# A change to a kernel

A Trainium2 kernel in raw Bass. Each change is traced through the code before it is run; then its result is given, and at the end why.

## The inputs

From the reference program:

~~~python
kernel_name = 'mk_sandwich_d2_jaxref_r8_7d4318'
~~~

The reference program's inputs, by name, type and shape:

~~~text
L0_attn_hidden_states: float32 [4, 256, 512]
L0_attn_W_in: float32 [2048, 512]
L0_attn_conv_w: float32 [1024, 4]
L0_attn_conv_b: float32 [1024]
L0_attn_W_x: float32 [64, 1024]
L0_attn_W_dt: float32 [1024, 32]
L0_attn_b_dt: float32 [1024]
L0_attn_A_log: float32 [1024, 16]
L0_attn_D: float32 [1024]
L0_attn_W_out: float32 [512, 1024]
L0_ffn_gate_w: int32 [1376, 512]
L0_ffn_gate_s: float32 [1376]
L0_ffn_up_w: int32 [1376, 512]
L0_ffn_up_s: float32 [1376]
L0_ffn_down_w: int32 [512, 1376]
L0_ffn_down_s: float32 [512]
L1_attn_Wq: float32 [4096, 512]
L1_attn_Wkr: float32 [512, 512]
L1_attn_Wdk: float32 [512, 512]
L1_attn_Wupk: float32 [512, 512]
L1_attn_Wupv: float32 [1024, 512]
L1_attn_Wo: float32 [512, 4096]
L1_ffn_w1: float32 [1792, 512]
L1_ffn_mean_w1: float32 [1792, 512]
L1_ffn_w2: float32 [512, 1792]
L1_ffn_mean_w2: float32 [512, 1792]
L1_ffn_w3: float32 [1792, 512]
L1_ffn_mean_w3: float32 [1792, 512]
~~~

## The kernel

This version passes the check below. Parts that the changes do not touch are left out, as marked.

~~~python
import numpy as np
import concourse.bass as bass
from concourse import mybir
F32 = mybir.dt.float32
F32R = mybir.dt.float32r
I32 = mybir.dt.int32
ALU = mybir.AluOpType
ACT = mybir.ActivationFunctionType
AX_X = mybir.AxisListType.X
P = 128
BATCH, SEQ, DM = 4, 256, 512
TOK = BATCH * SEQ
TT = TOK // P
KM = DM // P
HALF = 512
D_IN, N_ST, K_CONV, RANK = 1024, 16, 4, 32
KI = D_IN // P
NX = RANK + 2 * N_ST
# ... lines 19 to 21 left out
HEADS, GROUPS, HD = 32, 8, 128
HPG = HEADS // GROUPS
QT = SEQ // P
# ... lines 25 to 38 left out
KB = 1024
class Places:
    def __init__(self, nc, tag, start, end):
        self.nc, self.tag, self.at, self.end = nc, tag, start, end
# ... lines 43 to 48 left out
class Stretches:
    def __init__(self, nc, *stretches):
        self.places = [Places(nc, f"stretch{i}", a, b) for i, (a, b) in enumerate(stretches)]
    def __call__(self, name, shape, dt=F32):
        size = int(np.prod(shape[1:])) * 4
        for p in self.places:
            if p.at + size <= p.end:
                return p(name, shape, dt)
        raise ValueError(f"no room for {name}")
# ... lines 58 to 66 left out
def at_least(eng, sem, value):
    if isinstance(value, int) and value <= 0:
        return
    eng.wait_ge(sem, value)
# ... lines 71 to 82 left out
def f32(ap):
    return ap.bitcast(F32)
# ... lines 85 to 88 left out
def load_inputs(nc, M, x_in, consts):
    signals = Signals(nc)
    loaded = signals("inputs_loaded")
    made = signals("small_consts_made")
    with nc.Block() as block:
# ... lines 94 to 102 left out
        def _(pool):
            nc.gpsimd.memset(M.half[:, :], -0.5).then_inc(made, 1)
            nc.gpsimd.memset(M.ones[:, :], 1.0).then_inc(made, 1)
# ... lines 106 to 112 stand in the diff
    split_w, split_wl = sem("w_hi"), sem("w_lo")
    gated, h_hi, h_lo = sem("hidden_gated"), sem("hidden_hi"), sem("hidden_lo")
    h_first = sem("hidden_first")
    next_in, next_hi, next_lo = sem("next_weights_in"), sem("next_weights_hi"), sem("next_weights_lo")
    y_ready, scaled = sem("y_ready"), sem("y_scaled")
# ... lines 118 to 122 left out
    ahead_in, x_in = sem("ahead_in"), [sem(f"x_in{i}") for i in range(len(x_loads))]
    transposed, x_hi, x_lo, stored = sem("transposed"), sem("x_hi"), sem("x_lo"), sem("stored")
    if proj:
        if halves is None:
# ... lines 127 to 134 stand in the diff
    xn = [place(f"xn{i}", [P, DM]) for i in range(2)]
    ident = M.const[:, C_ID:C_ID + P]
    ps_y = [M.ps[:, 2 * i + 1, :] for i in range(2)]
# ... lines 138 to 143 stand in the diff
        return ps_y[s]
    def x_of(t):
        return M.x[:, t, :]
    with nc.Block() as block:
        @block.sync
        def _(sp):
            for i, (_, dst, src) in enumerate(x_loads):
                sp.dma_start(dst, src).then_inc(x_in[i], 16)
            for i, (dst, src) in enumerate(ahead):
                sp.dma_start(dst, src).then_inc(next_in if i < len(next_split) else ahead_in, 16)
            for t in range(TT if store else 0):
                sp.wait_ge(x_new, t + 1)
                sp.dma_start(last_out[t * P:(t + 1) * P, :], M.x[:, t, :]).then_inc(stored, 16)
            if store:
                sp.wait_ge(stored, 16 * TT)
            if ahead:
                at_least(sp, next_in, 16 * len(next_split))
                sp.wait_ge(ahead_in, 16 * (len(ahead) - len(next_split)))
        @block.tensor
        def _(pe):
            def next_product(i):
                bank, split, hi, lo = next_products[i]
                pe.wait_ge(next_hi, split + 1)
                pe.wait_ge(next_lo, split + 1)
                at_least(pe, x_lo, TT // 2)
                for k in range(KM):
                    for j, (w, x) in enumerate(((hi, M.xh), (hi, M.xl), (lo, M.xh))):
                        nc.tensor.matmul(M.ps[:, bank, :], w(k), x[:, k, 0:HALF], start=(k == 0 and j == 0),
                                         stop=(k == KM - 1 and j == 2))
            def transposes(t, s):
                at_least(pe, xn_ready, t + 1)
                at_least(pe, x_lo, t - 1)
                for c in range(KM):
# ... lines 177 to 183 stand in the diff
                            pe.wait_ge(h_hi, 1)
                        nc.tensor.matmul(ps_y[s], hh[s][:, k, :], wh[k], start=(k == 0), stop=False)
                    for k in range(K):
                        nc.tensor.matmul(ps_y[s], hh[s][:, k, :], wl[k], start=False, stop=False)
                    pe.wait_ge(h_lo, 1)
                    for k in range(K):
# ... lines 190 to 200 stand in the diff
                        nc.tensor.matmul(ps_y[s], hh[s][:, k, :], wl[k], start=False, stop=False)
                        mm = nc.tensor.matmul(ps_y[s], hl[s][:, k, :], wh[k], start=False, stop=(k == K - 1))
                    mm.then_inc(y_ready, 1)
                if next_products and TT <= t < TT + 2:
# ... lines 205 to 208 left out
                step(t, t % 2)
            for i in range(2, len(next_products)):
                next_product(i)
# ... lines 212 to 218 stand in the diff
                    src = hg[s][:, :, :]
                nc.scalar.activation(hh[s][:, :, :], src, ACT.Copy).then_inc(h_hi, 1)
            def x_high(t, s):
                at_least(act, transposed, t + 1)
                nc.scalar.activation(M.xh[:, :, cols(t, P)], ps_t[s].rearrange("p (c q) -> p c q", c=KM), ACT.Copy).then_inc(x_hi, 1)
# ... lines 224 to 227 left out
            def x_norm(t, s):
                act.wait_ge(x_shift, t + 1)
                at_least(act, transposed, t - 1)
# ... lines 231 to 237 stand in the diff
                if proj and not store and 0 <= t - 1 < TT:
                    x_norm(t - 1, 1 - s)
                if proj and t < TT:
                    y_norm(t, s)
                if 0 <= t - 2 < len(next_split):
# ... lines 243 to 249 stand in the diff
                hidden_hi(0, 0)
                for k in range(K):
                    nc.scalar.activation(wh[k], w_raw[:, k, :], ACT.Copy).then_inc(split_w, 1)
# ... lines 253 to 255 left out
        def _(pool):
            def gating(t, s):
                if gate is not None and t < TT:
                    at_least(pool, h_lo, t - 1)
                    nc.gpsimd.tensor_tensor(hg[s][:, :, :], hidden(t, s), gate(t, s),
# ... lines 261 to 268 stand in the diff
                nc.gpsimd.tensor_tensor(small[:, s, out:out + 1], small[:, s, col:col + 1], M.half[:, :],
                                        ALU.pow).then_inc(done, 1)
            to_new = 0 if proj or norm_only else 1
            def step(t, s):
                if not norm_only and t < TT:
                    rstd(y_var, y_rstd, 9, t, s, 8)
                if proj and t + 2 < TT:
                    hidden_low(t + 2, s)
                if not store and 0 <= t - to_new < TT:
# ... lines 278 to 284 stand in the diff
                    hidden_low(0, 0)
                else:
                    pool.wait_ge(h_lo, 1)
# ... lines 288 to 292 left out
        def _(dve):
            def x_norm(t, s):
                at_least(dve, x_rstd, t + 1)
                at_least(dve, transposed, t - 1)
                nc.vector.tensor_scalar(xn[s][:, :], x_of(t), small[:, s, 22:23], small[:, s, 25:26],
                                        ALU.subtract, ALU.mult).then_inc(xn_ready, 1)
            def x_low(t, s):
                dve.wait_ge(x_hi, t + 1)
                nc.vector.tensor_tensor(M.xl[:, :, cols(t, P)], ps_t[s].rearrange("p (c q) -> p c q", c=KM),
# ... lines 302 to 308 stand in the diff
                    at_least(dve, scaled, t + 1)
                nc.vector.bn_stats(small[:, s, 0:6], y).then_inc(y_stats, 1)
                at_least(dve, y_stats, t + 1)
# ... lines 312 to 327 left out
            def residual(t, s):
                at_least(dve, y_rstd, t + 1)
                at_least(dve, x_new, t)
                nc.vector.tensor_scalar(tmp[:, :], y_of(t, s), small[:, s, 6:7], small[:, s, 9:10],
                                        ALU.subtract, ALU.mult).then_inc(y_normed, 1)
# ... lines 333 to 348 left out
            def step_proj(t):
# ... lines 350 to 360 left out
                if 0 <= t - 3 < len(next_split):
                    raw, hi, lo = next_split[t - 3]
                    dve.wait_ge(next_hi, t - 2)
                    nc.vector.tensor_tensor(lo, raw, f32(hi), ALU.subtract).then_inc(next_lo, 1)
            def step(t):
                if not norm_only and t < TT:
                    y_moments_of(t, t % 2)
                if not (store or norm_only) and 0 <= t - to_norm < TT:
                    x_norm(t - to_norm, (t - to_norm) % 2)
                if 0 <= t - to_new < TT:
                    if not norm_only:
                        residual(t - to_new, (t - to_new) % 2)
                    if not store:
                        x_moments_of(t - to_new, (t - to_new) % 2)
                if norm_only and 0 <= t - to_norm < TT:
# ... lines 376 to 382 stand in the diff
                for k in range(K):
                    dve.wait_ge(split_w, k + 1)
                    nc.vector.tensor_tensor(wl[k], w_raw[:, k, :], f32(wh[k]), ALU.subtract).then_inc(split_wl, 1)
            for t in range(TT + max(to_norm, to_low)):
                if proj:
                    step_proj(t)
                else:
# ... lines 390 to 396 stand in the diff
    w_diff, w_sign, w_full, w_hi, w_lo = (sem("w_diff"), sem("w_sign"), sem("w_full"),
# ... lines 398 to 404 stand in the diff
    done = 0 if begun is None else 2
    if begun is None:
        wh = [place(f"wh{i}", [P, 2, KM, P], F32R) for i in range(2)]
        wl = [place(f"wl{i}", [P, 2, KM, P], F32R) for i in range(2)]
    else:
        wh, wl = begun
    mid = [place(f"mid{i}", [P, TOK]) for i in range(2 if kind != "diff" else 1)]
    if kind == "diff":
        full = [place(f"full{i}", [P, RC]) for i in range(2)]
    if diff is not None:
        DC = DIFF_COLS // N_SUMS
        at, held = place.at, F * DM * 4
        dw = [place("dw0", [P, 3, DC])]
        dm = [place("dm0", [P, 3, DC])]
        next_wh = Places(nc, f"{tag}_next", at, at + held)("wh", [P, F, DM], F32R)
        place.at = at + held
        dw.append(place("dw1", [P, 3, DC]))
        dm.append(place("dm1", [P, 3, DC]))
        next_raw, next_wl = next_w
        M.next_halves = [next_wh[:, k, :] for k in range(F)], [next_wl[:, k, :] for k in range(F)]
        M.next_range = at, at + held
# ... lines 426 to 430 left out
    ps = [[M.ps[:, 4 * s + 2 * a:4 * s + 2 * a + 2, :].rearrange("p a c -> p (a c)") for a in range(2)] for s in range(2)]
    with nc.Block() as block:
        @block.sync
        def _(sp):
            def step(f, s):
                if done == 0:
                    at_least(sp, w_full if kind == "diff" else w_lo, f - 1)
                    if not (isinstance(f, int) and f < 2):
                        sp.dma_start(raw[s][:, :], raw_dram[:, cols(f, RC)]).then_inc(raw_in[s], 16)
                        if kind == "diff":
                            sp.dma_start(base[s][:, :], base_dram[:, cols(f, RC)]).then_inc(raw_in[s], 16)
                elif exists(f + 2, F):
                    at_least(sp, w_lo, f + 1 - done)
                    sp.dma_start(raw[s][:, :], raw_dram[:, cols(f + 2, RC)]).then_inc(raw_in[s], 16)
                if diff is not None and exists(f, N_SUMS):
                    at_least(sp, d_abs, f * 3 - 3)
# ... lines 447 to 452 stand in the diff
            if ahead:
                sp.wait_ge(ahead_in, 16 * len(ahead))
            if diff is not None:
                sp.wait_ge(d_abs, 3 * N_SUMS)
        @block.tensor
        def _(pe):
            def step(f, s):
# ... lines 460 to 463 left out
                first = 1 if isinstance(f, int) and f < done else 0
                for a in range(2):
                    for k in range(KM):
                        for w, x in ((wh, M.xh), (wh, M.xl), (wl, M.xh)):
# ... lines 468 to 475 left out
        def _(act):
            def prepare(f, s):
                if kind == "diff":
# ... lines 479 to 482 left out
                else:
                    at_least(act, raw_in[s], (f - s) * 8)
                    src = raw[s][:, 0:WC]
                at_least(act, prod, 2 * (f - 1))
                nc.scalar.activation(flat(wh[s]), src, ACT.Copy).then_inc(w_hi, 1)
            def differences(f, s):
                for a in range(3):
                    at_least(act, d_sub, 3 * f + a + 1)
                    nc.scalar.activation(dw[s][:, a, :], dw[s][:, a, :], ACT.Abs,
                                         accum_out=diff["sums"][:, a, bass.ds(f, 1)]).then_inc(d_abs, 1)
# ... lines 493 to 498 stand in the diff
                if exists(f + 1, F) and not (isinstance(f, int) and f + 1 < done):
                    prepare(f + 1, 1 - s)
                if diff is not None and exists(f, N_SUMS) and done == 0:
                    differences(f, s)
                if diff is not None and isinstance(f, int) and f >= 7 and done == 0:
                    next_highs(f)
                if kind == "ssm":
                    at_least(act, prod, 2 * f + 1)
                    at_least(act, first_done, f - 1)
                    nc.scalar.activation(mid[s][:, :], ps[s][0], ACT.Identity, bias=M.vec[:, bass.ds(f + V_CB, 1)],
                                         scale=M.vec[:, bass.ds(f * K_CONV + V_CW + K_CONV - 1, 1)]).then_inc(tap, 1)
                    at_least(act, prod, 2 * f + 2)
                    nc.scalar.activation(gate[:, :, cols(f, SEQ)], by_batch(ps[s][1]),
# ... lines 512 to 515 left out
                else:
# ... lines 517 to 519 left out
                    sc = scales[0][:, bass.ds(f, 1)] if kind == "int" else 1.0
                    nc.scalar.activation(m[:, :], ps[s][0], ACT.Silu, scale=sc).then_inc(first_done, 1)
# ... lines 522 to 530 left out
        def _(pool):
            def lows(f, s):
# ... lines 533 to 536 left out
                nc.gpsimd.tensor_tensor(flat(wl[s]), src, f32(flat(wh[s])), ALU.subtract).then_inc(w_lo, 1)
            def difference(f, s):
                at_least(pool, raw_in[s], (f - s) * 16)
                at_least(pool, w_lo, f - 1)
                nc.gpsimd.tensor_tensor(full[s][:, :], raw[s][:, :], base[s][:, :], ALU.subtract).then_inc(w_diff, 1)
            def step(f, s):
# ... lines 543 to 546 left out
                if diff is not None and exists(f, N_SUMS):
                    at_least(pool, d_in[s], (f - s) * 48 + 96)
                    for a in range(3):
                        nc.gpsimd.tensor_tensor(dw[s][:, a, :], dw[s][:, a, :], dm[s][:, a, :], ALU.subtract).then_inc(d_sub, 1)
# ... lines 551 to 556 left out
        def _(dve):
            def int_lows(f, s):
                at_least(dve, w_hi, f + 1 - done)
                nc.vector.tensor_tensor(flat(wl[s]), raw[s][:, :], f32(flat(wh[s])), ALU.subtract).then_inc(w_lo, 1)
# ... lines 561 to 567 left out
            def step(f, s):
                if kind == "int" and exists(f + 1, F) and not (isinstance(f, int) and f + 1 < done):
                    int_lows(f + 1, 1 - s)
                if diff is not None and isinstance(f, int) and f >= 7:
                    for k in rows_at[f]:
                        dve.wait_ge(next_hi, k + 1)
                        nc.vector.tensor_tensor(next_wl[:, k, :], next_raw[:, k, :], f32(next_wh[:, k, :]), ALU.subtract).then_inc(next_lo, 1)
# ... lines 575 to 584 left out
                else:
                    at_least(dve, prod, 2 * f + 2)
                    at_least(dve, first_done, f + 1)
                    sc = scales[1][:, bass.ds(f, 1)] if kind == "int" else 1.0
                    nc.vector.scalar_tensor_tensor(hidden[:, bass.ds(f, 1), :].rearrange("p a c -> p (a c)"), ps[s][1],
                                                   sc, mid[s % len(mid)][:, :], ALU.mult, ALU.mult).then_inc(second_done, 1)
            if kind == "diff":
# ... lines 592 to 594 left out
            paired_steps(dve, F, step, tail=tail)
            if kind != "ssm":
                dve.wait_ge(second_done, F)
# ... lines 598 to 604 stand in the diff
    NT = NC * PAIRS
    OWN_AT = (1, 4)
    BANK, DECAY = (0, 1, 2, 3, 0, 4, 2, 3, 1, 4, 0, 3, 2, 4), (0, 1, 2, 0, 1, 2, 0, 1, 2, 3, 0, 1, 2, 3)
    CW = NC * SEQ
# ... lines 609 to 614 stand in the diff
    inflow_pool, inflow_pe, decayed, scanned = sem("inflow_pool"), sem("inflow_pe"), sem("decayed"), sem("scanned")
    decayed_first, y_copied, y_back = sem("decayed_first"), sem("y_copied"), sem("y_back")
    weighted, weighted_pool = sem("weighted"), sem("weighted_pool")
    summed, summed_pool, finished, skip_ready = sem("summed"), sem("summed_pool"), sem("finished"), sem("skip_ready")
    gated = sem("gated")
# ... lines 620 to 629 left out
    raw, sq, ssm = par("raw", [NX, TOK]), par("sq", [NX, TOK]), par("ssm", [P, TOK])
# ... lines 631 to 640 left out
    halves = [slice(h * HALF, (h + 1) * HALF) for h in range(2)]
# ... lines 642 to 666 left out
    def scans_by(s, p):
        return s * (PAIRS + 1) + p + 2
# ... lines 669 to 678 left out
    with nc.Block() as block:
        @block.sync
        def _(sp):
            def rows(b, dst, n, k):
                return dst, bc_dram[b:b + 1, n:n + k, :].broadcast_to((P, k, SEQ))
            def load(b):
                sp.wait_ge(inflow_pool, b * KI)
                sp.dma_start(*rows(b, bm[:, :, :], 0, NC)).then_inc(b_in, 16)
                for h in range(SLOTS):
                    sp.wait_ge(weighted_pool, b * KI * SLOTS - 2 + h)
                    sp.dma_start(*rows(b, cm[:, 4 * h:4 * h + 4, :], N_ST + 4 * h, 4)).then_inc(c_in[h], 16)
                    if h < OWN:
                        sp.wait_ge(weighted, b * KI * OWN - 1 + h)
                        n = 4 * SLOTS + NC * h
                        sp.dma_start(*rows(b, cm[:, n:n + NC, :], N_ST + n, NC)).then_inc(c_own_in[h], 16)
            sp.wait_ge(normed, 2)
            for b in range(BATCH):
                sp.dma_start(bc_dram[b, :, :], ssm[RANK:NX, b * SEQ:(b + 1) * SEQ]).then_inc(stored, 16)
            sp.wait_ge(stored, 16 * BATCH)
            sp.dma_start(bm[:, :, :], bc_dram[0:1, 0:NC, :].broadcast_to((P, NC, SEQ))).then_inc(bm_in, 16)
            sp.dma_start(cm[:, :, :], bc_dram[0:1, N_ST:2 * N_ST, :].broadcast_to((P, N_ST, SEQ))).then_inc(cm_in, 16)
            for b in range(1, BATCH):
                load(b)
            sp.wait_ge(scanned, (BATCH - 1) * KI * (PAIRS + 1))
            sp.wait_ge(u_ready, (BATCH - 1) * KI + 1)
            sp.dma_start(w_next[:, :, :], w_next_dram).then_inc(w_in, 16)
            sp.wait_ge(w_in, 16)
        @block.gpsimd
        def _(pool):
# ... lines 708 to 717 left out
            def gating(s):
                pool.wait_ge(finished, s + 1)
                nc.gpsimd.tensor_tensor(flat_x[:, cols(s, SEQ)], flat_x[:, cols(s, SEQ)], flat_gate[:, cols(s, SEQ)],
                                        ALU.mult).then_inc(gated, 1)
            def weigh(s, r, h, b):
# ... lines 723 to 726 left out
                pool.wait_ge(scanned, scans_by(s, (0, 3, 6)[h]))
# ... lines 728 to 758 left out
            pool.wait_ge(gated, TILES)
        @block.scalar
        def _(act):
            def keep(s):
                act.wait_ge(summed_pool, (s + 1) * SLOTS)
                at_least(act, y_back, s)
                nc.scalar.activation(y_kept, ps_y, ACT.Copy).then_inc(y_copied, 1)
            def finish(s):
                act.wait_ge(y_back, s + 1)
                nc.scalar.activation(flat_x[:, cols(s, SEQ)], ps_back, ACT.Copy).then_inc(finished, 1)
            def turn(s, r):
                act.wait_ge(u_flipped, s + 1)
                nc.scalar.activation(ut[r], ps_u, ACT.Copy).then_inc(u_turned, 1)
# ... lines 772 to 828 left out
            def root(h):
                act.wait_ge(eps_added, h + 1)
                nc.scalar.activation(sq[:, halves[h]], sq[:, halves[h]], ACT.Sqrt).then_inc(rooted, 1)
            nc.scalar.activation(M.vec[:, V_AL:V_D], M.vec[:, V_AL:V_D], ACT.Exp).then_inc(a_exp, 1)
            for h in range(2):
                act.wait_ge(raw_ready, h + 1)
                nc.scalar.activation(sq[:, halves[h]], ps_x[:, halves[h]], ACT.Square).then_inc(squared, 1)
                nc.scalar.activation(raw[:, halves[h]], ps_x[:, halves[h]], ACT.Copy).then_inc(kept, 1)
# ... lines 837 to 843 left out
            for i in range(KI, PIECES):
                if i == KI + 2:
                    act.wait_ge(b_flipped, 1)
                    nc.scalar.activation(b_turned[:, :].rearrange("p (i n) -> p i n", n=NT), ps_b[:, :, B_OWN:B_OWN + NT],
                                         ACT.Copy).then_inc(b_kept, 1)
# ... lines 849 to 853 left out
            for i, f in enumerate(LOG_ORDER):
# ... lines 855 to 860 left out
            turn(0, 0)
            act.wait_ge(dt_done, KI)
            decay_start(0)
# ... lines 864 to 871 stand in the diff
                dve.wait_ge(inflow_pool, s + 1)
                dve.wait_ge(decayed_first, s + 1)
                nc.vector.tensor_tensor_scan(half_slot(r, 0), decay_first, half_slot(r, 0), 0.0, ALU.mult, ALU.add).then_inc(scanned, 1)
            def recur(s, r, p):
# ... lines 876 to 882 left out
                nc.vector.tensor_tensor_scan(out, decay_of(r, p), state_of(r, p), 0.0, ALU.mult, ALU.add).then_inc(scanned, 1)
# ... lines 884 to 886 left out
            def weigh(s, r, i):
                dve.wait_ge(scanned, scans_by(s, OWN_AT[i]))
# ... lines 889 to 912 left out
            def mean_eps(h):
                dve.wait_ge(mean_ready, h + 1)
                nc.vector.tensor_scalar(sq[:, halves[h]], ps_m[:, halves[h]], RMS_EPS, None, ALU.add).then_inc(eps_added, 1)
            def normalise(h):
                dve.wait_ge(rooted, h + 1)
                nc.vector.reciprocal(sq[:, halves[h]], sq[:, halves[h]]).then_inc(inverse, 1)
                dve.wait_ge(inverse, h + 1)
                dve.wait_ge(kept, h + 1)
                nc.vector.tensor_tensor(ssm[0:NX, halves[h]], raw[:, halves[h]], sq[:, halves[h]], ALU.mult).then_inc(normed, 1)
# ... lines 922 to 932 left out
            for i, f in enumerate(LOG_ORDER):
# ... lines 934 to 937 left out
            dve.wait_ge(cm_in, 16)
            for d in [decay_first] + decay:
# ... lines 940 to 945 stand in the diff
                pe.wait_ge(u_ready, s + 1)
                at_least(pe, u_turned, s)
                at_least(pe, finished, s - 2)
                for t in range(QT):
                    mm = nc.tensor.transpose(ps_u[:, t * P:(t + 1) * P], u[r][:, t * P:(t + 1) * P], ident)
                mm.then_inc(u_flipped, 1)
            def inflow(s, r, p, b):
# ... lines 953 to 958 left out
                else:
                    at_least(pe, scanned, scans_by(s0, p0))
# ... lines 961 to 983 left out
            def back(s):
                pe.wait_ge(y_copied, s + 1)
                at_least(pe, finished, s)
                pe.wait_ge(u_turned, min(s + 3, TILES) if isinstance(s, int) else s + 3)
                for t in range(QT):
                    mm = nc.tensor.transpose(ps_back[:, t * P:(t + 1) * P], y_kept[:, t * P:(t + 1) * P], ident)
                mm.then_inc(y_back, 1)
# ... lines 991 to 1017 left out
            def mean(h):
                pe.wait_ge(squared, h + 1)
                nc.tensor.matmul(ps_m[:, halves[h]], block_mean[:, :], sq[:, halves[h]], start=True, stop=True).then_inc(mean_ready, 1)
# ... lines 1021 to 1029 left out
            for i in range(PIECES):
# ... lines 1031 to 1041 left out
                nc.tensor.matmul(ps_dt[i % 4], wdt[:, f * P:(f + 1) * P], ssm[:, halves[h]], start=True, stop=True).then_inc(pre, 1)
            pe.wait_ge(b_kept, 1)
            flip(0, 0)
            pe.wait_ge(diag_first, QT)
            inflow(0, 0, 0, 0)
            inflow(0, 0, 1, 0)
            pe.wait_ge(dt_done, KI)
# ... lines 1049 to 1056 stand in the diff
    sem = lambda n: signals(f"kv_{n}")
    R = ROPE_HALF
    NF, VC = 3 * KM, GROUPS * HD
    BUFS = 4
# ... lines 1061 to 1064 left out
    RING = 3
# ... lines 1066 to 1073 left out
    split = len(items) - RING
# ... lines 1075 to 1077 left out
    ps = [M.ps[:, 2 * s:2 * s + 2, :].rearrange("p a c -> p (a c)") for s in range(BUFS)]
# ... lines 1079 to 1084 left out
    with nc.Block() as block:
        @block.sync
        def _(sp):
# ... lines 1088 to 1093 left out
            sp.wait_ge(w_lo, split)
# ... lines 1095 to 1098 left out
        def _(pe):
# ... lines 1100 to 1115 left out
            nc.tensor.matmul(M.ps[:, 7, 0:3], M.ones[:, :], M.row_sums[:, :], start=True, stop=True).then_inc(total, 1)
# ... lines 1117 to 1131 left out
            pe.wait_ge(w_lo, split)
# ... lines 1133 to 1143 left out
        def _(act):
            def high(it):
# ... lines 1146 to 1150 left out
                nc.scalar.activation(hi, src, ACT.Copy).then_inc(w_hi, 1)
            def evacuate(f):
                act.wait_ge(prod, f + 1)
                src = ps[f % BUFS]
                if f >= NF:
                    if f == NF + TT // 2:
                        act.wait_ge(rotated, 4 * KM)
                    nc.scalar.activation(V[:, f - NF, :], src, ACT.Copy).then_inc(v_kept, 1)
                elif kinds[f] == "latent":
                    nc.scalar.activation(ch[:, f, :], src, ACT.Copy).then_inc(c_hi, 1)
                elif kinds[f] == "rotated":
                    j = (f - KM) // 2
                    at_least(act, rotated, 4 * (j - 1))
                    for q in range(4):
                        o = (q ^ 1) * R
                        nc.scalar.activation(turned[j % 2][q * R:(q + 1) * R, :], src[o:o + R, :], ACT.Copy).then_inc(turned_done, 1)
                else:
                    j = (f - KM) // 2
                    nc.scalar.activation(K[R:2 * R, 2 * j, :], src[0:R, :], ACT.Copy)
                    nc.scalar.activation(K[3 * R:4 * R, 2 * j, :], src[R:2 * R, :], ACT.Copy).then_inc(plain_act, 1)
# ... lines 1171 to 1228 left out
def attention_mlp_phase(nc, M, place, raw, wqh, wql, K, V, acc, wq, wo, w_mlp, b_mlp, hidden, down, mid,
                        mw_raw, mw_base, mwh, mwl, xn, down_halves):
    signals = Signals(nc)
    sem = lambda n: signals(f"att_{n}")
# ... lines 1233 to 1250 left out
    prod, gated, kept = sem("mlp_products"), sem("mlp_gated"), sem("mlp_hidden_kept")
# ... lines 1252 to 1298 left out
    with nc.Block() as block:
# ... lines 1300 to 1476 left out
        def _(act):
# ... lines 1478 to 1541 left out
            def gate(f):
# ... lines 1543 to 1695 left out
        def _(dve):
# ... lines 1697 to 1773 left out
            def down_low(k):
# ... lines 1775 to 1869 left out
def program(nc, D, out, stop_after=None, taps=None):
    M = type("Memory", (), {})()
    M.ps = nc.alloc_psum_tensor("psum", [P, 8, HALF], F32)
    base = (nc.sbuf_base + 31) // 32 * 32
    end = nc.sbuf_usable_end // 32 * 32
    resident = Places(nc, "res", base, base + 6 * KB)
    M.const = resident("const", [P, C_END])
    M.ones = resident("ones", [P, P])
    M.half = resident("half", [P, 1])
    M.diff_sums = resident("diff_sums", [P, 3, N_SUMS])
    M.row_sums = resident("row_sums", [P, 3])
    M.coeff = resident("coeff", [P, 3])
    z = resident.at
    at = lambda tag, kb: Places(nc, tag, z + kb * KB, end)
    M.x = at("tok", 0)("x", [P, TT, DM])
    opnd = at("opnd", 16)
    M.xh, M.xl = opnd("xh", [P, KM, TOK], F32R), opnd("xl", [P, KM, TOK], F32R)
    M.scratch32 = at("scratch", 16)("s", [P, 8 * TOK])
    mamba = at("ssm", 48)
    x_conv = mamba("x_conv", [P, BATCH, KI * SEQ])
    gate = mamba("gate", [P, BATCH, KI * SEQ])
    dt = mamba("dt", [P, BATCH, KI * SEQ])
    M.vec = mamba("vec", [P, V_END])
    free = (mamba.at - z + KB - 1) // KB
    par = at("par", free)
    wx, wdt, block_mean = par("wx", [P, KI, NX]), par("wdt", [P, D_IN]), par("block_mean", [NX, NX])
    ssm_in = at("in", free + 8)
    in_raw = [ssm_in(f"raw{i}", [P, 2 * KM * P]) for i in range(2)]
    w_res = at("w_out", 116)("w", [P, KI, DM])
    scan_places = at("scan", free + 19)
    bm, cm = scan_places("bm", [P, 2, SEQ]), scan_places("cm", [P, N_ST, SEQ])
    b_turned = scan_places("b_turned", [P, TT * (N_ST - 2)])
    diag = scan_places("diag", [P, QT, N_ST - 2, P]), at("diag_odd", free)("diag", [P, QT, N_ST - 2, P])
    more_decay = [at("decays", free + 15 + 2 * i)(f"decay{i}", [P, HALF]) for i in range(2)]
    top = 190
    gu = at("gu", top)
    gu_raw = [gu(f"raw{i}", [P, 2 * KM * P], I32) for i in range(2)]
    sc = [gu("gate_s", [P, F0]), gu("up_s", [P, F0])]
    kv = Places(nc, "kvr", end - 12 * KB, end)
    kv_raw = [kv(f"raw{i}", [P, GROUPS * HD]) for i in range(3)]
    query = at("query", 176)
    wq_raw, wqh, wql = query("raw", [P, KM * HPG * HD]), query("wqh", [P, KM, HPG * HD], F32R), query("wql", [P, KM, HPG * HD], F32R)
    RC = (2 * KM * P + DM)
    def step_weights(buffers, dram, width):
        return [(b[:, 0:width], dram[:, i * width:(i + 1) * width]) for i, b in enumerate(buffers)]
    load_inputs(nc, M, D["x"], D["const"])
    if stop_after == "load": return M
    tokens = D["x"].rearrange("(t p) c -> p t c", p=P)
    finish_phase(nc, "n0", M, at("n0", free), 0, norm_only=True,
                 x_loads=[(t, M.x[:, t:u, :], tokens[:, t:u, :]) for t, u in ((1, 2), (2, 4), (4, TT))],
                 ahead=step_weights(in_raw, D["w_in"], 2 * KM * P) + [(M.vec[:, :], D["vec"]), (M.const[:, P:], D["const"][:, P:])])
    if stop_after == "n0": return M
    widen_phase(nc, "in", M, ssm_in, KI, "ssm", D["w_in"], x_conv=x_conv, gate=gate, raw=in_raw,
# ... lines 1923 to 1929 stand in the diff
    hidden = mlp("hidden", [P, F0, TOK])
    down_at = mlp.at
    down = mlp("down", [P, F0, DM], I32)
    down_low = Places(nc, "down_low", down_at, mlp.at)("wl", [P, F0, DM], F32R)
    scale_row = mlp("down_s", [P, DM])
    mlp0 = mlp.at
# ... lines 1936 to 1952 stand in the diff
    kv_w = at("kv_w", 176)
    kv_wh, kv_wl = [[kv_w(f"{n}{i}", [P, KM * P], F32R) for i in range(3)] for n in ("wh", "wl")]
    block = lambda w: (lambda k: w[:, k * P:(k + 1) * P])
    finish_phase(nc, "fb", M, Stretches(nc, (mlp0, halves_from), (halves_to, z + 176 * KB)), F0, hidden=plain(hidden),
                 halves=M.next_halves, out_scale=scale_row,
                 next_split=[(kv_raw[i][:, 0:KM * P], kv_wh[i][:, :], kv_wl[i][:, :]) for i in range(3)],
                 next_products=[(2 * i, i, block(kv_wh[i]), block(kv_wl[i])) for i in range(3)],
                 ahead=step_weights(kv_raw, D["w_kv"], KM * P))
# ... lines 1961 to 1963 left out
    K, V = att("k", [P, GROUPS, TOK]), att("v", [P, TT, GROUPS * HD])
    M.K, M.V, M.ch = K, V, ch
    key_value_phase(nc, M, at("kv", 144), at("kvv", 128), kv_raw, kv_wh, kv_wl, K, V, ch, cl, D["w_kv"], D["w_upv"],
# ... lines 1967 to 1969 left out
    place = Stretches(nc, (z + 64 * KB, z + 80 * KB), (z + 144 * KB, z + 176 * KB), (query.at, end))
# ... lines 1971 to 1983 left out
    last = Stretches(nc, (z + 16 * KB, z + 48 * KB), (z + 82 * KB, z + 100 * KB), (z + 176 * KB, z + 196 * KB))
# ... lines 1985 to 2042 left out
def kernel(**inputs):
# ... lines 2044 to 2047 left out
    D = {n: nc.dram_tensor(f"in_{n}", v.shape, mybir.dt.from_np(v.dtype), kind="ExternalInput").ap() for n, v in arrays.items()}
    D["bc"] = nc.dram_tensor("bc_rows", (BATCH, 2 * N_ST, SEQ), F32).ap()
# ... lines 2050 to 2053 left out
~~~

## The check

Each version is built for the chip and then run in the instruction-level simulator with its race detector on. The run must end, and the outputs must be finite and agree with the reference within bounds. A version can fail by a data race, a semaphore race, a deadlock, NaN or inf, wrong values, a read of memory that it has not written, or a refusal by the build. The simulator fills memory that was never written with NaN and refuses most reads of bytes that still belong to an earlier tile. The race detector takes semaphore waits and drains, with what follows from them, as order. Queue order serves between TensorE's matmuls and transposes, except in the row-tile case below; on another engine it does not order a compute instruction's write after an earlier compute instruction's read, whatever the distance. It also counts as data races, when nothing orders them, two engines on one PSUM bank and 32-partition quadrant, reads included; two matmuls from different row tiles of one tiling mode into one bank and quadrant; and two Pool instructions in which different Q7 cores both read or both write the same 16 partitions, the cores being counted from each operand's start partition. A wait on an engine's compute instruction covers its earlier compute instructions. Most reads of SBUF or PSUM bytes last written under another tensor's name are refused, padding included.

## Change 1, to the kernel above

~~~diff
--- before.py
+++ after.py
@@ -106,7 +106,7 @@
             pool.wait_ge(made, 2)
     signals.close()
 def finish_phase(nc, tag, M, place, K, hidden=None, gate=None, w_raw=None, acc=None,
-                 out_scale=None, last_out=None, norm_only=False, ahead=(), x_loads=(), halves=None, next_split=(), next_products=()):
+                 out_scale=None, last_out=None, norm_only=False, ahead=(), x_loads=(), halves=None, begun=None, next_split=(), next_products=()):
     signals = Signals(nc)
     sem = lambda n: signals(f"{tag}_{n}")
     proj = hidden is not None
@@ -127,8 +127,11 @@
             wh, wl = [[place(f"{n}{k}", [P, DM], F32R)[:, :] for k in range(K)] for n in ("wh", "wl")]
         else:
             wh, wl = halves
-        hh = [place(f"hh{i}", [P, K, P], F32R) for i in range(2)]
-        hl = [place(f"hl{i}", [P, K, P], F32R) for i in range(2)]
+        if begun is None:
+            hh = [place(f"hh{i}", [P, K, P], F32R) for i in range(2)]
+            hl = [place(f"hl{i}", [P, K, P], F32R) for i in range(2)]
+        else:
+            hh, hl = begun
         hg = [place(f"hg{i}", [P, K, P]) for i in range(2)] if gate is not None else None
     small = place("small", [P, 2, 32])
     tmp = place("tmp", [P, DM])
@@ -138,6 +141,7 @@
     ps_t = [M.ps[:, 2 * i + 5, :] for i in range(2)]
     store = last_out is not None
     lag = 1 if norm_only else 2
+    made, split = (0, 0) if begun is None else (1, 2)
     def y_of(t, s):
         if not proj:
             return acc[:, bass.ds(t, 1), :].rearrange("p a c -> p (a c)")
@@ -177,7 +181,9 @@
                     mm = nc.tensor.transpose(ps_t[s][:, c * P:(c + 1) * P], xn[s][:, c * P:(c + 1) * P], ident)
                 mm.then_inc(transposed, 1)
             def step(t, s):
-                if proj and t == 0 and halves is not None:
+                if t < made:
+                    pass
+                elif proj and t == 0 and halves is not None:
                     pe.wait_ge(h_first, 1)
                     for k in range(K):
                         if k == K // 2:
@@ -190,11 +196,11 @@
                         mm = nc.tensor.matmul(ps_y[s], hl[s][:, k, :], wh[k], start=False, stop=(k == K - 1))
                     mm.then_inc(y_ready, 1)
                 elif proj and t < TT:
-                    at_least(pe, h_hi, t + 1)
-                    at_least(pe, h_lo, t + 1)
+                    at_least(pe, h_hi, t + 1 - split)
+                    at_least(pe, h_lo, t + 1 - split)
                     at_least(pe, x_new, t - 1)
                     for k in range(K):
-                        if isinstance(t, int) and t == 0:
+                        if t == 0:
                             pe.wait_ge(split_w, k + 1)
                             pe.wait_ge(split_wl, k + 1)
                         nc.tensor.matmul(ps_y[s], hh[s][:, k, :], wh[k], start=(k == 0), stop=False)
@@ -212,7 +218,7 @@
         @block.scalar
         def _(act):
             def hidden_hi(t, s):
-                at_least(act, y_ready, t - 1)
+                at_least(act, y_ready, t - 1 - made)
                 src = hidden(t, s)
                 if gate is not None:
                     at_least(act, gated, t + 1)
@@ -231,7 +237,7 @@
                 nc.scalar.activation(xn[s][:, :], x_of(t), ACT.Identity, scale=small[:, s, 25:26],
                                      bias=small[:, s, 26:27]).then_inc(xn_ready, 1)
             def step(t, s):
-                if proj and t + 1 < TT:
+                if proj and split <= t + 1 < TT:
                     hidden_hi(t + 1, 1 - s)
                 if not store and t > lag:
                     x_high(t - lag - 1, (t - lag - 1) % 2)
@@ -243,7 +249,9 @@
                     raw, hi, _ = next_split[t - 2]
                     act.wait_ge(next_in, 16 * len(next_split))
                     nc.scalar.activation(hi, raw, ACT.Copy).then_inc(next_hi, 1)
-            if proj and halves is not None:
+            if split:
+                pass
+            elif proj and halves is not None:
                 nc.scalar.activation(hh[0][:, 0:K // 2, :], hidden(0, 0)[:, 0:K // 2, :], ACT.Copy).then_inc(h_first, 1)
                 nc.scalar.activation(hh[0][:, K // 2:K, :], hidden(0, 0)[:, K // 2:K, :], ACT.Copy).then_inc(h_hi, 1)
             elif proj:
@@ -261,8 +269,8 @@
                                             ALU.mult).then_inc(gated, 1)
             def hidden_low(t, s):
                 src = hidden(t, s) if gate is None else hg[s][:, :, :]
-                at_least(pool, y_ready, t - 1)
-                at_least(pool, h_hi, t + 1)
+                at_least(pool, y_ready, t - 1 - made)
+                at_least(pool, h_hi, t + 1 - split)
                 nc.gpsimd.tensor_tensor(hl[s][:, :, :], src, f32(hh[s][:, :, :]), ALU.subtract).then_inc(h_lo, 1)
             def rstd(var, done, out, t, s, col):
                 at_least(pool, var, t + 1)
@@ -278,7 +286,7 @@
                     rstd(x_var, x_rstd, 25, t - to_new, (t - to_new) % 2, 24)
                 if proj:
                     gating(t + 3, 1 - s)
-            if proj:
+            if proj and not split:
                 gating(0, 0)
                 gating(1, 1)
                 if halves is None:
@@ -302,7 +310,7 @@
                                         f32(M.xh[:, :, cols(t, P)]), ALU.subtract).then_inc(x_lo, 1)
             def y_moments_of(t, s):
                 if proj:
-                    at_least(dve, y_ready, t + 1)
+                    at_least(dve, y_ready, t + 1 - made)
                 y = y_of(t, s)
                 if out_scale is not None:
                     nc.vector.tensor_tensor(y, ps_y[s], out_scale[:, :], ALU.mult).then_inc(scaled, 1)
@@ -376,7 +384,9 @@
                     x_norm(t - to_norm, (t - to_norm) % 2)
                 if not store and 0 <= t - to_low < TT:
                     x_low(t - to_low, (t - to_low) % 2)
-            if proj and halves is not None:
+            if split:
+                pass
+            elif proj and halves is not None:
                 dve.wait_ge(h_hi, 1)
                 nc.vector.tensor_tensor(hl[0][:, :, :], hidden(0, 0), f32(hh[0][:, :, :]), ALU.subtract).then_inc(h_lo, 1)
             elif proj:
@@ -390,7 +400,7 @@
                     step(t)
     signals.close()
 def widen_phase(nc, tag, M, place, F, kind, raw_dram, base_dram=None, hidden=None,
-                x_conv=None, gate=None, scales=None, coeff=None, second=None, diff=None, raw=None, base=None, ahead=(), next_w=None, begun=None):
+                x_conv=None, gate=None, scales=None, coeff=None, second=None, diff=None, raw=None, base=None, ahead=(), next_w=None, next_w_dram=None, begun=None):
     signals = Signals(nc)
     sem = lambda n: signals(f"{tag}_{n}")
     raw_in, ahead_in = [sem("raw_in0"), sem("raw_in1")], sem("ahead_in")
@@ -398,7 +408,7 @@
                                                   sem("w_hi"), sem("w_lo"))
     prod, first_done, second_done = sem("products"), sem("first_done"), sem("second_done")
     tap = sem("tap")
-    next_hi, next_lo = sem("next_weight_hi"), sem("next_weight_lo")
+    next_in, next_hi, next_lo = sem("next_weight_in"), sem("next_weight_hi"), sem("next_weight_lo")
     d_in, d_sub, d_abs = [sem("diff_in0"), sem("diff_in1")], sem("diff_sub"), sem("diff_abs")
     WC = 2 * KM * P
     RC = WC + DM if kind == "diff" else WC
@@ -447,6 +457,8 @@
                     for a, (w, m) in enumerate(diff["pairs"]):
                         sp.dma_start(dw[s][:, a, :], w[:, cols(f, DC)]).then_inc(d_in[s], 16)
                         sp.dma_start(dm[s][:, a, :], m[:, cols(f, DC)]).then_inc(d_in[s], 16)
+                if diff is not None and isinstance(f, int) and f == 2:
+                    sp.dma_start(next_raw[:, :, :], next_w_dram).then_inc(next_in, 16)
             paired_steps(sp, F, step, tail=tail)
             for dst, src in ahead:
                 sp.dma_start(dst, src).then_inc(ahead_in, 16)
@@ -493,6 +505,7 @@
             def next_highs(f):
                 if f == N_SUMS - 1:
                     act.wait_ge(d_abs, 3 * (N_SUMS - 1))
+                act.wait_ge(next_in, 16)
                 for k in rows_at[f]:
                     nc.scalar.activation(next_wh[:, k, :], next_raw[:, k, :], ACT.Copy).then_inc(next_hi, 1)
             def step(f, s):
@@ -598,7 +611,7 @@
             if diff is not None:
                 dve.wait_ge(next_lo, F)
     signals.close()
-def scan_phase(nc, M, place, par, x_conv, gate, dt, bc_dram, bm, cm, b_turned, diag, more_decay, w_next, w_next_dram, wx, wdt, block_mean):
+def scan_phase(nc, M, place, par, x_conv, gate, dt, bc_dram, bm, cm, b_turned, diag, more_decay, w_next, w_next_dram, out_halves, out_hidden, wx, wdt, block_mean):
     signals = Signals(nc)
     sem = lambda n: signals(f"scan_{n}")
     NC, PAIRS, SLOTS, OWN = 2, 7, 3, 2
@@ -609,6 +622,11 @@
     HW = 2 * CW
     TILES = BATCH * KI
     w_in = sem("next_weight_in")
+    out_hi, out_lo, token_hi, token_lo = sem("out_weight_hi"), sem("out_weight_lo"), sem("token_hi"), sem("token_lo")
+    out_wh, out_wl = out_halves
+    hh, hl = out_hidden
+    token_tile = lambda t: x_conv[:, t // QT, :].rearrange("p (d c) -> p d c", d=KI)[:, :, (t % QT) * P:(t % QT + 1) * P]
+    ps_out = M.ps[:, 1, :]
     b_in, c_in = sem("b_in"), [sem(f"c_in{h}") for h in range(SLOTS)]
     c_own_in = [sem(f"c_own_in{i}") for i in range(OWN)]
     heads_zero, u_ready, u_flipped, u_turned = sem("heads_zero"), sem("u_ready"), sem("u_flipped"), sem("u_turned")
@@ -864,8 +882,14 @@
             for p in range(3):
                 decay_pair(0, 0, p)
             pairs(act, body)
+            act.wait_ge(gated, (BATCH - 1) * KI)
+            nc.scalar.activation(hh[0][:, :, :], token_tile(0), ACT.Copy).then_inc(token_hi, 1)
+            act.wait_ge(w_in, 16)
+            for k in range(KI):
+                nc.scalar.activation(out_wh[k], w_next[:, k, :], ACT.Copy).then_inc(out_hi, 1)
             keep(TILES - 1)
             finish(TILES - 1)
+            nc.scalar.activation(hh[1][:, :, :], token_tile(1), ACT.Copy).then_inc(token_hi, 1)
         @block.vector
         def _(dve):
             def recur_first(s, r):
@@ -940,6 +964,13 @@
                 nc.vector.memset(by_state(d)[:, :, 0:1], 0.0).then_inc(heads_zero, 1)
             dve.wait_ge(heads_zero, 5)
             pairs(dve, body)
+            dve.wait_ge(token_hi, 1)
+            nc.vector.tensor_tensor(hl[0][:, :, :], token_tile(0), f32(hh[0][:, :, :]), ALU.subtract).then_inc(token_lo, 1)
+            for k in range(KI):
+                dve.wait_ge(out_hi, k + 1)
+                nc.vector.tensor_tensor(out_wl[k], w_next[:, k, :], f32(out_wh[k]), ALU.subtract).then_inc(out_lo, 1)
+            dve.wait_ge(token_hi, 2)
+            nc.vector.tensor_tensor(hl[1][:, :, :], token_tile(1), f32(hh[1][:, :, :]), ALU.subtract).then_inc(token_lo, 1)
         @block.tensor
         def _(pe):
             def flip(s, r):
@@ -1049,8 +1080,20 @@
             inflow(0, 0, 2, 0)
             pairs(pe, body)
             own_sums(TILES - 1, 1)
+            pe.wait_ge(scanned, scans_by(TILES - 1, -1))
+            pe.wait_ge(token_hi, 1)
+            for k in range(KI):
+                pe.wait_ge(out_hi, k + 1)
+                nc.tensor.matmul(ps_out, hh[0][:, k, :], out_wh[k], start=(k == 0), stop=False)
             slot_sums(TILES - 1, 1, 2)
-            back(TILES - 1)
+            pe.wait_ge(token_lo, 1)
+            for k in range(KI):
+                if k == KI // 2:
+                    back(TILES - 1)
+                nc.tensor.matmul(ps_out, hl[0][:, k, :], out_wh[k], start=False, stop=False)
+            for k in range(KI):
+                pe.wait_ge(out_lo, k + 1)
+                nc.tensor.matmul(ps_out, hh[0][:, k, :], out_wl[k], start=False, stop=(k == KI - 1))
     signals.close()
 def key_value_phase(nc, M, place, spare, raw, wh, wl, K, V, ch, cl, w_kv, w_v, wq_raw, wqh, wql, wq):
     signals = Signals(nc)
@@ -1923,7 +1966,13 @@
                 ahead=[(wx[:, :, :], D["w_x"]), (wdt[:, :], D["w_dt"]), (block_mean[:, :], D["block_mean"])])
     M.x_conv, M.gate, M.dt = x_conv, gate, dt
     if stop_after == "in": return M
-    scan_phase(nc, M, scan_places, par, x_conv, gate, dt, D["bc"], bm, cm, b_turned, diag, more_decay, w_res, D["w_out"], wx, wdt, block_mean)
+    out_high = at("out_high", 80)("wh", [P, KI, DM], F32R)
+    out_low = at("out_low", 116)("wl", [P, KI, DM], F32R)
+    out_halves = [[w[:, k, :] for k in range(KI)] for w in (out_high, out_low)]
+    out_hidden = [[at(f"out_{n}{i}", kb)("h", [P, KI, P], F32R) for i, kb in enumerate(kbs)]
+                  for n, kbs in (("hh", (96, 100)), ("hl", (112, 132)))]
+    scan_phase(nc, M, scan_places, par, x_conv, gate, dt, D["bc"], bm, cm, b_turned, diag, more_decay, w_res, D["w_out"],
+               out_halves, out_hidden, wx, wdt, block_mean)
     if stop_after == "scan": return M
     tile_of = lambda a: (lambda t, s: a[:, t // QT, :].rearrange("p (d c) -> p d c", d=KI)[:, :, s * P:(s + 1) * P])
     mlp = at("mlp0", 48)
@@ -1936,17 +1985,16 @@
     wide = at("mi_w", top - 16)
     mi_wh, mi_wl = [[wide(f"{n}{i}", [P, 2, KM, P], F32R) for i in range(2)] for n in ("wh", "wl")]
     part = lambda w, a: (lambda k: w[:, a, k, :])
-    finish_phase(nc, "fa", M, Stretches(nc, (z + 80 * KB, down_at), (z + 132 * KB, z + (top - 16) * KB), (gu.at, end)), KI,
-                 hidden=tile_of(x_conv), w_raw=w_res,
+    finish_phase(nc, "fa", M, Stretches(nc, (z + 136 * KB, z + (top - 16) * KB)), KI,
+                 hidden=tile_of(x_conv), halves=out_halves, begun=out_hidden,
                  next_split=[(gu_raw[i][:, 0:2 * KM * P],) + tuple(w[i][:, :, :, :].rearrange("p a k o -> p (a k o)") for w in (mi_wh, mi_wl))
                              for i in range(2)],
                  next_products=[(4 * i + 2 * a, i, part(mi_wh[i], a), part(mi_wl[i], a)) for i in range(2) for a in range(2)],
                  ahead=step_weights(gu_raw, D["w_gu"], 2 * KM * P) + [(sc[0][:, :], D["gate_s"]), (sc[1][:, :], D["up_s"]),
-                                                                        (down[:, :, :], D["w_down"]),
                                                                         (scale_row[:, :], D["down_s"].broadcast_to((P, DM)))])
     if stop_after == "fa": return M
     widen_phase(nc, "mi", M, Places(nc, "mi", mlp0, z + (top - 16) * KB), F0, "int", D["w_gu"], hidden=hidden, scales=sc, raw=gu_raw,
-                next_w=(down, down_low), begun=(mi_wh, mi_wl),
+                next_w=(down, down_low), next_w_dram=D["w_down"], begun=(mi_wh, mi_wl),
                 diff=dict(pairs=[(D["dw1"], D["dm1"]), (D["dw3"], D["dm3"]), (D["dw2"], D["dm2"])], sums=M.diff_sums))
     plain = lambda a: (lambda t, s: a[:, :, t * P:(t + 1) * P])
     halves_from, halves_to = M.next_range
~~~

### Trace

1. The hunks in order.
- `finish_phase` signature: gains `begun`.
- Operands: `hh, hl = begun` replaces four 4 KiB placements.
- `made, split = (1, 2)` when begun.
- PE step: t < made skipped; waits on `h_hi`, `h_lo` shifted by split.
- ACT/Pool: `y_ready` waits shifted by made, `h_hi` by split; `hidden_hi` only from tile 2; prologues skipped.
- DVE: `y_ready` shifted by made; prologue skipped.
- `widen_phase`: `next_w_dram`, semaphore `next_in`, a DMA at f == 2, a wait in `next_highs`.
- `scan_phase`: output weight halves, hidden halves of tokens 0 and 1, and `ps_out` = bank 1; four semaphores; new work in the tails of ACT, DVE and PE.
- `program`: `out_high` at 80, `out_low` at 116, hh at 96 and 100, hl at 112 and 132 (KB offsets from z). "fa" has a single stretch 136..174, drops the `down` load, keeps the `scale_row` load. "mi" loads `down`.

2. Map of the scan operands. x_conv is 48..80, gate 80..112, dt 112..144, each 8 KB per batch. out_high [P,8,512] is 16 KB: 80..96, gate batches 0 and 1. hh lies at 96..104, gate batch 2. hl[0] is 112..116 (dt batch 0), hl[1] 132..136 (dt batch 2). ACT first does `act.wait_ge(gated, (BATCH - 1) * KI)` = 24. Gatings 0..23 have then read gate batches 0..2 and written x batches 0..2. token_tile(0) and (1) are both x_conv batch 0, so their bytes are final and the overwritten gate is dead. Closed.

3. dt under hl: is it still read? Printed `sp.wait_ge(scanned, 192)` and `u_ready, 25` guard the same dt batches for w_next. DVE writes hl[0] after token_hi 1, which covers ACT's earlier reads and, through gated 24, Pool's earlier ones. Closed for printed users.

4. out_low and w_next share 116..132. For row k ACT reads `w_next[:, k, :]` and increments out_hi; DVE waits k + 1, then writes `out_wl[k]` over exactly that row. The read of w_next row k+1 touches bytes not yet renamed. An elementwise subtract at identical addresses reads each element before replacing it. PE waits out_lo k + 1. Closed.

5. Bank 1: `ps_out = M.ps[:, 1, :]`. If BANK's entries were PSUM bank numbers (the lines that use them are left out), BANK[8] = 1 would put tile 31 (r = 1), pair 1 in this bank, finished at scans_by(31, 1) = 251, while the new wait is scans_by(31, -1) = 249. Does anything cover 251? DVE weigh waits scans_by(31, 4) = 254 for its second part, and `own_sums(TILES - 1, 1)` precedes on PE; its wait on `weighted` is in left-out lines. On DVE itself token_hi and the rest do not matter to the bank. That point stays open on unseen lines, though a sum of weighted products can hardly be issued without that wait.

6. Tail deadlock check. PE: token_hi 1 needs gated 24, from tiles long finished. out_hi needs w_in, whose SP waits are on batch 3's start. slot_sums(31) precedes ACT keep(31), which follows the out_hi casts. PE back(31) needs y_copied 32 from keep(31), reached after slot_sums. token_lo 1 comes from DVE after its body. ACT finish(31) needs y_back 32, issued in the middle of the hl products. No cycle.

7. Accumulation in bank 1: start on the first hh product, then 23 without start, the last with stop. slot_sums and back write ps_y and ps_back; ps_y's and ps_back's definitions are left out. By the Trainium skill's PSUM page a start clears bits only in its own bank and quadrants. Bank 1 is ps_y[0] in `finish_phase` (2*0+1), so fa reads the right one.

8. Phase boundary. fa's DVE has at_least(y_ready, 0) for t = 0, so nothing is waited; the last PE products have no increment. Does the Block end order them? In the earlier code the last `x_low` of a finish phase is not waited on before `signals.close()`, yet the next phase's PE reads M.xl; the block exit must therefore order completion. The same covers hl[1], token_lo 2.

9. fa counts. PE t=1: h_hi ≥ 0, reads hh[1], hl[1], y_ready becomes 1. ACT at t=1 runs hidden_hi(2): y_ready ≥ 0, hh[0] free since the scan phase; h_hi = 1. Pool hidden_low(2, 0) at step 0: h_hi ≥ 1, y_ready ≥ 0, writes hl[0], h_lo = 1. PE t=2 waits 1 and 1. Middle: hidden_hi(4) waits y_ready ≥ 2, meaning products 1 and 2 done, so hh[0] is free. t=7: waits 6 and 6; six increments exist. DVE t=7 waits y_ready 7; seven increments. The counts agree.

10. The memory of fa during these steps. Its own small, tmp and xn sit at 136 and up, about 6.25 KB out of 38. But hh, hl and the halves now lie in 80..136, and fa's `ahead` still writes `scale_row`. Where is it? `mlp = at("mlp0", 48)`: hidden is F0 × 4 KB, down F0 × 2 KB, scale_row 2 KB. So scale_row occupies 48 + 6·F0 .. 50 + 6·F0. F0's definition is left out, so its value has to be bounded.

11. Bounds on F0. In the passing version fa loaded down and scale_row from its start while w_res at 116..132 was still being read, so 50 + 6·F0 ≤ 116: F0 ≤ 11. The code peels f >= 7, so F0 ≥ 8. The passing fa placed wh+wl 32 KB, hh+hl 16, small 0.25, tmp 2, xn 4 = 54.25 KB in (80..down_at), (132..174), (gu.at..end). With F0 = 11 the first stretch is 12 KB, the second 42, and the third about 4 KB (gu.at is 198 KB plus 128 bytes). With F0 = 10 it is 8 + 42 + about 4 = 54, about at or under the need. F0 = 11 also makes mlp0 = 116, exactly where w_out starts.

12. Consequence for each F0. F0 = 11: scale_row 114..116, inside hl[0] 112..116. F0 = 9: 102..104, inside hh[1]. F0 = 8: 96..98, inside hh[0]. Only F0 = 10 (108..110) misses all of them, and step 11 makes it unlikely.

13. Order between the accesses at F0 = 11. SP issues `sp.dma_start(dst, src)` for scale_row at block start and increments ahead_in, waited on only by SP at the end. Pool writes all of hl[0] in hidden_low(2, 0), whose own wait is h_hi 1 and nothing else; PE then reads it for tile 2. Neither waits on ahead_in. A DMA write and a Pool write on 114..116 have no order. The later reads of scale_row in fb would also find hl data there.

14. `mi`: the down DMA at f == 2 goes to 92..114, beyond hidden, and fa's operands there are dead. ACT waits next_in 16. Whether `paired_steps` gives an int f == 2 is in unseen lines; if not, ACT would hang. DVE's reads of next_raw follow next_hi, so they are covered by that wait.

15. Weighing: the counts, the scan tail and the in-place low halves hold. The fault met first is in fa: the unguarded scale_row DMA against hl[0], on every schedule if F0 = 11. The bank 1 wait and the f == 2 issue rest on unseen lines and rank below. The expected result is a data race.

Verdict before the run: it fails with a data race (chance of passing: 19 in 100).

### Result

The version failed with a data race.

~~~text
RaceCondition: Single-core race (core 0)
WRITE(out_hl0_h_994) without proper synchronization with prior op WRITE(mlp0_down_s_6829) that updates fa_ahead_in to 48, but this WRITE only waited on fa_ahead_in >= 0 since its last clear or decrement (128 increments before that are not counted). The prior op is SDMA packets on HWDGE queue of SP (qSPDynamicHW) engines 0,1,2,3,4,5,6,7,8,9,10,11,12,13,14,15 (#46 on engine 0).
Prior Instruction I-6845 :  SP DMACopy out=[dt.float32@mlp0_down_s_6829_set:[[512, 128], [1, 512]]] in=[dt.float32@in_down_s_set:[[0, 128], [1, 512]]] queue=qSPDynamicHW mode=Copy oob_is_err=True cce_op=AluOpType.bypass single_packet=False ant_dge_precooked=True  update:S[fa_ahead_in]+=16
Current Instruction I-7218 :  PL TensorTensor wait:S[fa_hidden_hi]>=1 out=[dt.float32r@out_hl0_h_994_set:[[1024, 128], [1, 1024]]] in=[dt.float32@ssm_x_conv_59_set+2048:[[8192, 128], [256, 8], [1, 128]], dt.float32@out_hh0_h_992_set:[[1024, 128], [1, 1024]]] op=AluOpType.subtract  update:S[fa_hidden_lo]++1
~~~

## Trying a fix

Steps 12 and 13 found this fault: I-6845 loads `scale_row` (`mlp0_down_s`) in "fa" and raises fa_ahead_in to 48, while Pool's I-7218, which writes `out_hl0`, has fa_hidden_hi >= 1 as its own only wait. The overlap settles F0 = 11. The load must follow fa's last use of hl[0].

~~~diff
--- before.py
+++ after.py
@@ -1991,9 +1991,9 @@
                              for i in range(2)],
                  next_products=[(4 * i + 2 * a, i, part(mi_wh[i], a), part(mi_wl[i], a)) for i in range(2) for a in range(2)],
-                 ahead=step_weights(gu_raw, D["w_gu"], 2 * KM * P) + [(sc[0][:, :], D["gate_s"]), (sc[1][:, :], D["up_s"]),
-                                                                        (scale_row[:, :], D["down_s"].broadcast_to((P, DM)))])
+                 ahead=step_weights(gu_raw, D["w_gu"], 2 * KM * P) + [(sc[0][:, :], D["gate_s"]), (sc[1][:, :], D["up_s"])])
     if stop_after == "fa": return M
     widen_phase(nc, "mi", M, Places(nc, "mi", mlp0, z + (top - 16) * KB), F0, "int", D["w_gu"], hidden=hidden, scales=sc, raw=gu_raw,
                 next_w=(down, down_low), next_w_dram=D["w_down"], begun=(mi_wh, mi_wl),
+                ahead=[(scale_row[:, :], D["down_s"].broadcast_to((P, DM)))],
                 diff=dict(pairs=[(D["dw1"], D["dm1"]), (D["dw3"], D["dm3"]), (D["dw2"], D["dm2"])], sums=M.diff_sums))
     plain = lambda a: (lambda t, s: a[:, :, t * P:(t + 1) * P])
~~~

The load moves to "mi", whose block starts after fa has ended; SP issues it after its steps and waits for ahead_in 16, so fb finds the row complete. At F0 = 11 hidden ends at 92, down at 114, the row at 116, where mi's own places begin. fa's wait falls to two loads by itself. The remaining risk is the down load at f == 2, which needs `paired_steps` to give that step as an int; otherwise ACT waits forever on next_in. Chance of passing: 77 in 100.

The patched version passed the check.

The run confirms that the pair is ordered and that `paired_steps` gives SP an integer f == 2; the patched version was not run on a chip. The patch cures the fault and keeps `begun` and the scan-phase products. It gives up the overlap of the `scale_row` load with "fa". "The load must follow fa's last use of hl[0]" is too strict: another address for `scale_row` or `hl[0]` would also serve.

## Why change 1 failed

Two writes of the same bytes need an order between them. That rule is the check's, and the Trainium skill's DMA page leaves only the completion semaphore as order for a DMA. In the passing kernel `hl` was placed by `Stretches`, away from `scale_row`. A chip would be harmed: a load that lands first is overwritten by `hl[0]` before "fb" multiplies by it, and one that lands late can spoil a tile's low half (not run).

The trace in hindsight. The verdict before the run was right. Step 13 decided it, and steps 10 to 12 supplied the address. F0 = 11 in step 11 was inferred from space sums because its definition is left out; the message's overlap with `out_hl0` agrees, since 8, 9 and 10 give 96, 102 and 108. The pass of the patched version settles, for the checker only, step 5's doubt over bank 1 and step 14's over an integer f == 2, as it keeps those lines. Step 8 rested on inference from the earlier code about the block exit.

To carry over. When working buffers move to hand-chosen addresses, compute the byte range of every prefetch destination still loaded in that phase, and check each overlap with a buffer in both directions. Either the load lands and its data is used for the last time before the buffer is written, or the load is issued after the buffer's last use. A wait on the load's completion semaphore alone would order the two writes here, but `hl[0]` would still overwrite the row that "fb" needs.
